# A change to a kernel

A Trainium2 kernel in Tile for eight cores. Each change is traced through the code before it is run; then its result is given, and at the end why.

## The inputs

From the reference program:

~~~python
kernel_name = 'mk_adj_preln_d4_adj_r2_9f3f6d'
~~~

The reference program's inputs, by name, type and shape, before any split over the cores:

~~~text
x: bfloat16 [8, 1024, 64]
adj: bfloat16 [1024, 1024]
L0_gnn_H: bfloat16 [1024, 64]
L0_gnn_W: bfloat16 [64, 64]
L0_gnn_W_ind: bfloat16 [64, 64]
L0_gnn_a_node: bfloat16 [64]
L0_gnn_a_gn: bfloat16 [64]
L0_gnn_a_ge: bfloat16 [64]
L0_gnn_fcW: bfloat16 [64, 128]
L0_gnn_fcb: bfloat16 [128]
L0_gnn_av: bfloat16 [128]
L1_gnn_W: bfloat16 [64, 64]
L1_gnn_a: bfloat16 [128]
L2_gnn_net_params: bfloat16 [8192]
L3_gnn_Wh: bfloat16 [8, 64, 128]
L3_gnn_bh: bfloat16 [8, 128]
L3_gnn_W_out: bfloat16 [1024, 64]
L3_gnn_b_out: bfloat16 [64]
~~~

## The kernel

This version passes the check below. Parts that the changes do not touch are left out, as marked.

~~~python
import ml_dtypes
import numpy as np
import concourse.bass as bass
import concourse.tile as tile
from concourse import mybir
from contextlib import ExitStack
F32 = mybir.dt.float32
BF = mybir.dt.bfloat16
I32 = mybir.dt.int32
I16 = mybir.dt.int16
ALU = mybir.AluOpType
ACT = mybir.ActivationFunctionType
# ... lines 13 to 17 left out
def bc(ap, n):
    return ap.unsqueeze(len(ap.shape)).broadcast_to(list(ap.shape) + [n])
def bmid(ap, n):
    return ap.unsqueeze(1).broadcast_to([ap.shape[0], n, ap.shape[1]])
def exact(tc, ins, c):
    nc = tc.nc
    V, S, G, T, D = nc.vector, nc.scalar, nc.gpsimd, nc.tensor, nc.sync
    xin, X, mine, adjT, idb, idf, wcat, fcb, fcbb = (c[k] for k in ("xin", "X", "mine", "adjT", "idb", "idf", "wcat", "fcb", "fcbb"))
    with ExitStack() as es:
        wp = es.enter_context(tc.sbuf_pool(name="xw", bufs=1))
# ... lines 28 to 43 left out
        V.tensor_copy(out=X[:], in_=xin[:])
# ... lines 45 to 66 left out
        def transp(src):
            ps = psB([64, 1024], BF)
            for t in range(8):
                T.transpose(ps[:, t * 128 : (t + 1) * 128], src[:, t, :], idb)
# ... lines 71 to 78 left out
        def adj_mul(rhs, ncol, evac):
            for tq in range(2):
# ... lines 81 to 85 left out
                evac(ps, slice(tq * 4, tq * 4 + 4))
# ... lines 87 to 90 left out
        def attend(score, vals, o):
            for t in range(8):
# ... lines 93 to 100 left out
                for tm in range(8):
                    T.transpose(ps[:, tm, :], pe[:, tm, :], idb)
                pT = sb2([128, 8, 128], BF, "pT")
                S.copy(out=pT[:], in_=ps[:])
                pso = psB([128, 64])
                for tm in range(8):
                    T.matmul(pso[:], lhsT=pT[:, tm, :], rhs=vals[:, tm, :], start=(tm == 0), stop=(tm == 7))
# ... lines 108 to 115 left out
        for t in range(8):
# ... lines 117 to 121 left out
            S.copy(out=hwi[:, t, 0:64], in_=ps[:, 66:130])
        ps = mm2(wcat[:, 65:66].broadcast_to([64, 64]), hT, 64)
        lg = sb([64, 1024], F32, "lg")
        S.copy(out=lg[:], in_=ps[:])
        V.scalar_tensor_tensor(out=lg[:], in0=lg[:], scalar=0.2, in1=lg[:], op0=ALU.mult, op1=ALU.max)
        mb = sb([64, 1024], F32, "mb")
        V.tensor_tensor(out=lg[:], in0=lg[:], in1=c["mT"], op=ALU.mult)
        V.tensor_scalar(out=mb[:], in0=c["mT"], scalar1=1.0e9, scalar2=-1.0e9, op0=ALU.mult, op1=ALU.add)
        V.tensor_tensor(out=lg[:], in0=lg[:], in1=mb[:], op=ALU.add)
        mx = sb([64, 1], F32, "mx")
        V.reduce_max(out=mx[:], in_=lg[:], axis=AX.X)
        V.tensor_scalar(out=mx[:], in0=mx[:], scalar1=-1.0, scalar2=None, op0=ALU.mult)
        al = sb([64, 1024], BF, "al")
        De = sb([64, 1], F32, "De")
        S.activation(out=al[:], in_=lg[:], func=ACT.Exp, bias=mx[:], accum_out=De[:])
        V.reciprocal(out=De[:], in_=De[:])
        ps = psB([128, 8, 64], BF)
        for t in range(8):
            T.transpose(ps[:, t, :], al[:, t * 128 : (t + 1) * 128], idb[:64, :64])
        aln = sb([128, 8, 64], BF, "aln")
        V.tensor_copy(out=aln[:], in_=ps[:])
        ps = psB([64, 64])
# ... lines 144 to 146 left out
        V.tensor_scalar(out=ha[:, 1, :], in0=ps[:], scalar1=De[:], scalar2=None, op0=ALU.mult)
        aggx = sb([64, 64], BF, "aggx")
        V.tensor_copy(out=aggx[:], in_=ha[:, 1, :])
        he = sb([64, 64], F32, "he")
        elu(ha[:, 0, :], ha[:, 1, :], he[:])
        ps = psB([64, 2, 64])
# ... lines 153 to 155 left out
        V.tensor_copy(out=haT[:], in_=ps[:])
        ps = psB([128, 64])
        T.matmul(ps[:], lhsT=c["fcW"][:], rhs=haT[:, 0, :], start=True, stop=True)
        th = sb([128, 64], BF, "th")
        S.activation(out=th[:], in_=ps[:], func=ACT.Tanh, bias=fcb[:, 0:1])
        ps = psB([64, 2])
# ... lines 162 to 164 left out
        V.tensor_copy(out=sg[:], in_=ps[:])
        ps = psB([128, 2, 64])
        for i in range(2):
            T.matmul(ps[:, i, :], lhsT=sg[:, i : i + 1].broadcast_to([64, 128]), rhs=idf[:64, :64], start=True, stop=True)
        sgb = sb([128, 2, 64], F32, "sgb")
        V.tensor_copy(out=sgb[:], in_=ps[:])
        cf = sb([128, 8, 64], F32, "cf")
        V.tensor_tensor(out=cf[:], in0=c["mk"], in1=bmid(sgb[:, 0, :], 8), op=ALU.mult)
        be = sb([128, 8, 64], F32, "be")
        V.tensor_scalar(out=be[:], in0=c["mk"], scalar1=1.0e9, scalar2=-1.0e9, op0=ALU.mult, op1=ALU.add)
        V.tensor_tensor(out=cf[:], in0=cf[:], in1=be[:], op=ALU.add)
        m8 = sb([128, 8], F32, "m8")
        V.reduce_max(out=m8[:], in_=cf[:], axis=AX.X)
        V.tensor_tensor(out=cf[:], in0=cf[:], in1=bc(m8[:], 64), op=ALU.subtract)
        S.activation(out=cf[:], in_=cf[:], func=ACT.Exp)
        V.reduce_sum(out=m8[:], in_=cf[:], axis=AX.X)
        V.reciprocal(out=m8[:], in_=m8[:])
        V.tensor_tensor(out=cf[:], in0=cf[:], in1=bc(m8[:], 64), op=ALU.mult)
        V.tensor_tensor(out=be[:], in0=bmid(sgb[:, 1, :], 8), in1=bc(gn[:], 64), op=ALU.add)
        S.activation(out=be[:], in_=be[:], func=ACT.Tanh, scale=0.5)
        V.tensor_scalar(out=be[:], in0=be[:], scalar1=0.5, scalar2=0.5, op0=ALU.mult, op1=ALU.add)
        pair = sb([128, 2, 8, 64], F32, "pair")
        V.memset(pair[:, 1], 0.0)
        for e in range(64):
            ps = psB([128, 64])
            T.matmul(ps[:], lhsT=idb[0:64, e : e + 1].broadcast_to([64, 128]), rhs=aggx[:], start=True, stop=True)
# ... lines 191 to 193 left out
            V.tensor_tensor(out=z[:], in0=hW[:], in1=bmid(ab[:], 8), op=ALU.subtract)
            V.tensor_tensor(out=z[:], in0=z[:], in1=bc(be[:, :, e], 64), op=ALU.mult)
            V.tensor_tensor(out=z[:], in0=z[:], in1=bmid(ab[:], 8), op=ALU.add)
# ... lines 197 to 207 left out
        V.tensor_copy(out=pb16[:], in_=pair[:])
# ... lines 209 to 218 left out
        V.tensor_tensor(out=ci[:], in0=s2[:, 0, :], in1=s2[:, 1, :], op=ALU.subtract)
        S.activation(out=ci[:], in_=ci[:], func=ACT.Tanh, scale=0.5)
        V.tensor_scalar(out=ci[:], in0=ci[:], scalar1=0.5, scalar2=0.5, op0=ALU.mult, op1=ALU.add)
        V.tensor_tensor(out=X[:], in0=X[:], in1=pair[:, 1], op=ALU.add)
        df = sb([128, 8, 64], F32, "df")
        V.tensor_tensor(out=df[:], in0=pair[:, 0], in1=pair[:, 1], op=ALU.subtract)
        V.tensor_tensor(out=df[:], in0=df[:], in1=bc(ci[:], 64), op=ALU.mult)
        V.tensor_tensor(out=X[:], in0=X[:], in1=df[:], op=ALU.add)
# ... lines 227 to 229 left out
        for t in range(8):
# ... lines 231 to 233 left out
            S.copy(out=wh[:, t, :], in_=ps[:, 0:64])
        ps = mm2(c["w1c"][:, 65:66].broadcast_to([64, 128]), hT)
        e2b = sb([128, 8, 128], F32, "e2b")
        S.copy(out=e2b[:].rearrange("p a b -> p (a b)"), in_=ps[:])
# ... lines 238 to 250 left out
        V.tensor_tensor(out=X[:], in0=X[:], in1=df[:], op=ALU.add)
# ... lines 252 to 268 left out
        V.tensor_copy(out=hT3[:], in_=transp(h)[:])
        h3 = sb([128, 8, 64], BF, "h3")
        V.tensor_copy(out=h3[:], in_=h[:])
# ... lines 272 to 282 left out
        for hd in range(8):
# ... lines 284 to 289 left out
            S.activation(out=catT[:, hd, :], in_=ps[:], func=ACT.Identity, bias=c["bhf"][:, hd : hd + 1])
            V.scalar_tensor_tensor(out=catT[:, hd, :], in0=catT[:, hd, :], scalar=0.01, in1=catT[:, hd, :], op0=ALU.mult, op1=ALU.max)
        h2 = sb([128, 8, 64], BF, "h2")
        ps = psB([128, 8, 64])
# ... lines 294 to 296 left out
        V.tensor_copy(out=h2[:], in_=ps[:])
        h2T = transp(h2)
        attend(scores(h2T, h2T), h2, o1)
        V.tensor_tensor(out=o1[:], in0=o1[:], in1=bmid(c["bof"][:], 8), op=ALU.add)
        V.scalar_tensor_tensor(out=o1[:], in0=o1[:], scalar=0.01, in1=o1[:], op0=ALU.mult, op1=ALU.max)
        V.tensor_tensor(out=mine[:], in0=X[:], in1=o1[:], op=ALU.add)
def kernel(tc, ins, outs):
    nc = tc.nc
    V, S, G, T, D = nc.vector, nc.scalar, nc.gpsimd, nc.tensor, nc.sync
    out = outs[0]
    with ExitStack() as es:
        cp = es.enter_context(tc.sbuf_pool(name="const", bufs=1))
        esW = es.enter_context(ExitStack())
        wp = esW.enter_context(tc.sbuf_pool(name="work", bufs=1))
# ... lines 311 to 326 left out
        S.dma_start(out=con[:], in_=c1[:, :])
        idb = con[:, 0:128]
        trib = con[:, 128:256]
        con2 = cp.tile([128, 2057], BF, name="con2")
        jdiag = con2[:, 2048:2056]
# ... lines 332 to 340 left out
        S.dma_start(out=wcat[:, 66:130], in_=ins["L0_gnn_W_ind"][:, :])
        S.dma_start(out=Hn[:], in_=ins["L0_gnn_H"].rearrange("(p t) e -> p t e", t=8))
# ... lines 343 to 347 left out
        G.dma_start(out=fcW[:], in_=ins["L0_gnn_fcW"][:, :])
        fcbb = cp.tile([128, 2], BF, name="fcbb")
        G.dma_start(out=fcbb[:, 0:1], in_=ins["L0_gnn_fcb"].rearrange("(p o) -> p o", o=1))
        G.dma_start(out=fcbb[:, 1:2], in_=ins["L0_gnn_av"].rearrange("(p o) -> p o", o=1))
# ... lines 352 to 361 left out
        bh8 = cp.tile([8, 128], BF, name="bh8")
        bo1 = cp.tile([1, 64], BF, name="bo1")
        for g2 in range(2):
            D.dma_start(out=wpad[g2 * 64 : (g2 + 1) * 64, g2], in_=ins["L3_gnn_Wh"].rearrange("h c d -> c h d"))
        D.dma_start(out=wo[:], in_=ins["L3_gnn_W_out"].rearrange("(h d) c -> d h c", h=8))
        D.dma_start(out=bh8[:], in_=ins["L3_gnn_bh"][:, :])
        D.dma_start(out=bo1[:], in_=ins["L3_gnn_b_out"].rearrange("(o c) -> o c", o=1))
        onesb = cp.tile([128, 128], BF, name="onesb")
        G.memset(onesb[:], 1.0)
        kc5 = cp.tile([128, K0 // 2], F32, name="kc5")
        for g2 in range(2):
            gr = slice(g2 * 64, g2 * 64 + 64)
            for i in range(K0 // 2):
                G.memset(kc5[gr, i : i + 1], float(2 * i + g2 + 1))
# ... lines 376 to 385 left out
        G.tensor_copy(out=idf[:], in_=idb)
        nidb = cp.tile([128, 128], BF, name="nidb")
        G.tensor_scalar(out=nidb[:], in0=idb, scalar1=-1.0, scalar2=None, op0=ALU.mult)
        zrow = cp.tile([1, 512], BF, name="zrow")
        G.memset(zrow[:], 0.0)
        X = cp.tile([128, 8, 64], F32, name="X")
        adjn_v = adjn[:].rearrange("p t (m s) -> p t s m", s=8)
        adjT = cp.tile([128, 8, 1024], BF, name="adjT")
        def center(src, dt, st=None):
            if st is None:
# ... lines 396 to 405 left out
            half_c(slice(0, 4))
            V.tensor_tensor(out=dd[:], in0=dd[:], in1=dd[:], op=ALU.mult)
            V.tensor_scalar(out=vv[:], in0=vv[:], scalar1=4.0 / 64, scalar2=4e-5, op0=ALU.mult, op1=ALU.add)
            half_c(slice(4, 8))
# ... lines 410 to 427 left out
        def norm_bound(ps, col, name):
            T.matmul(ps[:], lhsT=col.broadcast_to([64, 128]), rhs=col, start=True, stop=True)
            b = cp.tile([128, 1], F32, name=name)
            def first():
                V.tensor_scalar(out=b[:], in0=ps[:], scalar1=66.0, scalar2=None, op0=ALU.mult)
                G.tensor_tensor(out=b[:], in0=b[:], in1=half[:], op=ALU.pow)
            return b, first, lambda: V.tensor_scalar(out=b[:], in0=b[:], scalar1=-1.0, scalar2=None, op0=ALU.mult)
        def transp(pool, src, hf, o, E, relu=True):
            ps = pool([64, 512], BF)
            for i in range(4):
                T.transpose(ps[:, i * 128 : (i + 1) * 128], src[:, hf * 4 + i, :], idb)
            sl = slice(hf * 512, hf * 512 + 512)
            if E is S:
# ... lines 441 to 457 left out
        def psT(shape, dt=F32):
            return pt.tile(shape, dt, name="pst", tag="t")
        def psQ(shape, dt=F32):
            return pq.tile(shape, dt, name="psq_", tag="q")
        def adjT_mm(tm):
            ps = (psT if tm % 2 == 0 else psB)([128, 8, 128], BF)
            for t in range(8):
                T.transpose(ps[:, t, :], adjn_v[:, t, tm, :], idb)
            return ps
        def adjT_ev(tm, ps):
            (S.copy if tm % 2 == 0 else V.tensor_copy)(out=adjT[:, tm, :].rearrange("p (t n) -> p t n", t=8), in_=ps[:])
# ... lines 469 to 474 left out
        G.tensor_copy(out=wcat[:, 0:64], in_=w0[:])
        def warm(n):
            ps = psG([128, 512])
            for i in range(n):
                T.matmul(ps[:], lhsT=onesb[:], rhs=onesb[:].unsqueeze(1).broadcast_to([128, 4, 128]), start=True, stop=True)
        psw = psQ([64, 64], BF)
        T.transpose(psw[:], w0[:], idb[:64, :64])
# ... lines 482 to 485 left out
        V.tensor_copy(out=w0T[:], in_=psw[:])
        psw = psQ([64, 2])
        T.matmul(psw[:], lhsT=w0T[:], rhs=avec[:, 0:2], start=True, stop=True)
        V.tensor_copy(out=wcat[:, 64:66], in_=psw[:])
        transp(psB, xc, 1, hT, S)
        c0, c0_first, c0_neg = norm_bound(psT([128, 1]), wcat[:, 65:66], "c0")
# ... lines 492 to 495 left out
        rstd(
# ... lines 497 to 500 left out
            lambda: V.tensor_scalar(out=mk[:], in0=Hn[:].unsqueeze(2).broadcast_to([128, 8, 2, 64]), scalar1=0.0, scalar2=None, op0=ALU.is_gt),
# ... lines 502 to 510 left out
        tqs = [(slice(0, 3), 3), (slice(3, 6), 3), (slice(6, 8), 2)]
# ... lines 512 to 520 left out
        psm = [psT([128, 512], BF), psQ([128, 512], BF)]
        for c in range(2):
            for t in range(4):
                T.transpose(psm[c][:, t * 128 : (t + 1) * 128], mk[:, c * 4 + t].rearrange("p a e -> p (a e)"), idb)
            S.copy(out=mT[:, c * 512 : (c + 1) * 512], in_=psm[c][:])
        warm(1)
# ... lines 527 to 530 left out
        warm(1)
        V.scalar_tensor_tensor(out=sn[:], in0=gs[:, :, 1], scalar=0.2, in1=gs[:, :, 1], op0=ALU.mult, op1=ALU.max)
        S.activation(out=hww[:, :, 64], in_=sn[:], func=ACT.Exp, bias=c0[:])
        for (tt, n), ps in zip(tqs, pw_):
            V.tensor_tensor(out=hW[:, tt], in0=ps[:, :n, 0:64], in1=bc(y[:, tt], 64), op=ALU.mult)
            S.copy(out=hwi[:, tt, 0:64], in_=ps[:, :n, 66:130])
        V.tensor_tensor(out=hww[:, :, 0:64], in0=hW[:], in1=hww[:, :, 64:65].broadcast_to([128, 8, 64]), op=ALU.mult)
        ps = psB([128, 65])
# ... lines 539 to 541 left out
        def rank(c):
            cs = slice(c * 512, (c + 1) * 512)
# ... lines 544 to 546 left out
        warm(2)
        rank(0)
        D0 = wp.tile([128, 2], F32, name="D0")
        V.reciprocal(out=D0[:, 1:2], in_=ps[:, 64:65])
        ha = wp.tile([128, 2, 64], F32, name="ha")
        he = wp.tile([128, 64], F32, name="he")
        S.activation(out=he[:], in_=ps[:, 0:64], func=ACT.Exp, scale=D0[:, 1:2])
        S.activation(out=ha[:, 1, :], in_=ps[:, 0:64], func=ACT.Copy, scale=D0[:, 1:2])
        S.copy(out=D0[:, 0:1], in_=ps[:, 64:65])
        rank(1)
        V.tensor_scalar(out=he[:], in0=he[:], scalar1=1.0, scalar2=-1.0, op0=ALU.min, op1=ALU.add)
        V.tensor_tensor(out=ha[:, 0, :], in0=ha[:, 1, :], in1=he[:], op=ALU.max)
        for g2 in range(2):
            gr = slice(g2 * 64, g2 * 64 + 64)
            G.tensor_copy(out=aggx[gr, g2], in_=ha[gr, 1])
# ... lines 562 to 566 left out
        V.tensor_copy(out=haT[:], in_=psh[:])
        hwb = hWf[:].unsqueeze(1).broadcast_to([128, 2, 64, 8])
# ... lines 569 to 573 left out
        def slot_mm(k, ths=(0, 1)):
            if 0 in ths:
                kps[k] = psA([128, 8, 2, 64])
            for th in ths:
                hs = slice(th * 4, th * 4 + 4)
                T.matmul(kps[k][:, hs], lhsT=nidb[:], rhs=hW[:, hs].unsqueeze(2).broadcast_to([128, 4, 2, 64]), start=True, stop=False)
                for t in range(th * 4, th * 4 + 4):
                    T.matmul(kps[k][:, t].rearrange("p k f -> p (k f)"), lhsT=oh[:, k, t * 128 : (t + 1) * 128], rhs=aggx[:].rearrange("p k f -> p (k f)"), start=False, stop=(t % 4 == 3))
        def slot_ev(k):
            dk[k] = w2.tile([128, 2, 64, 8], BF, name="dk", tag="kx")
            S.copy(out=dk[k][:].rearrange("p k f t -> p t k f"), in_=kps[k][:])
        def slot_mix(k):
            bk = bmb[:, 2 * k : 2 * k + 2, :].unsqueeze(2).broadcast_to([128, 2, 64, 8])
            z[k] = w2.tile([128, 2, 64, 8], BF, name="hz", tag="hpe")
            V.tensor_tensor(out=z[k][:], in0=dk[k][:], in1=bk, op=ALU.mult)
            V.tensor_tensor(out=z[k][:], in0=z[k][:], in1=hwb, op=ALU.add)
            ez[k] = w2.tile([128, 2, 64, 8], BF, name="hez", tag="hpT")
            S.activation(out=ez[k][:], in_=z[k][:], func=ACT.Exp)
        def slot_elu(k):
            V.tensor_scalar(out=ez[k][:], in0=ez[k][:], scalar1=1.0, scalar2=-1.0, op0=ALU.min, op1=ALU.add)
            V.tensor_tensor(out=ez[k][:], in0=ez[k][:], in1=z[k][:], op=ALU.max)
            ck = cfb[:, 2 * k : 2 * k + 2, :].unsqueeze(2).broadcast_to([128, 2, 64, 8])
            ec[k] = w2.tile([128, 2, 64, 8], BF, name="hec", tag="hec")
            (V if k == L - 1 else G).tensor_tensor(out=ec[k][:], in0=ez[k][:], in1=ck, op=ALU.mult)
        def slot_sum(k):
            for i in range(2):
                T.matmul(psg[:], lhsT=idb, rhs=ec[k][:, i].rearrange("p f t -> p (f t)"), start=(k + i == 0), stop=(k + i == L))
        psb = psQ([128, 1])
        T.matmul(psb[:], lhsT=onesb[:], rhs=aab[:, 0:1], start=True, stop=True)
        pst = psB([128, 64])
        T.matmul(pst[:], lhsT=fcW[:], rhs=haT[:, 0, :], start=True, stop=True)
        th = wp.tile([128, 64], BF, name="th")
        S.activation(out=th[:], in_=pst[:], func=ACT.Tanh, bias=fcb[:, 0:1])
        for tt, n in tqs:
            S.copy(out=hWf[:, :, tt].rearrange("p f t -> p t f"), in_=hW[:, tt])
        pss = psB([128, 2])
        grs = [slice(g2 * 64, g2 * 64 + 64) for g2 in range(2)]
        for gr in grs:
            T.matmul(pss[gr, 1:2], lhsT=haT[:, 1, :], rhs=avec[:, 2:3], start=True, stop=True)
        V.tensor_scalar(out=nmx[:], in0=psb[:], scalar1=-1.0, scalar2=None, op0=ALU.mult)
        one_hot(1)
        for gr in grs:
            T.matmul(pss[gr, 0:1], lhsT=th[:], rhs=fcbb[:, 1:2], start=True, stop=True)
        slot_mm(0, (0,))
        sx = wp.tile([128, 3], BF, name="sx")
        V.tensor_copy(out=sx[:, 1:2], in_=pss[:, 1:2])
        one_hot(2)
        V.tensor_tensor(out=sx[:, 2:3], in0=pss[:, 1:2], in1=sx[:, 1:2], op=ALU.subtract)
        S.activation(out=sx[:, 0:1], in_=pss[:, 0:1], func=ACT.Exp, bias=nmx[:])
        one_hot(3)
        one_hot(4)
        psS = [psB([128, 8, L, 3]) for _ in grs]
        for i in range(L):
# ... lines 627 to 639 stand in the diff
        S.activation(out=be[:], in_=be[:], func=ACT.Tanh, scale=0.5)
        m8 = wp.tile([128, 8], F32, name="m8")
        V.reduce_sum(out=m8[:], in_=sc[:, :, :, 0], axis=AX.X)
        m8r = wp.tile([128, 8], F32, name="m8r")
        V.reciprocal(out=m8r[:], in_=m8[:])
        V.tensor_scalar(out=bmb[:].rearrange("p k t -> p t k"), in0=be[:], scalar1=-0.5, scalar2=0.5, op0=ALU.mult, op1=ALU.add)
        V.tensor_tensor(out=cfb[:].rearrange("p k t -> p t k"), in0=sc[:, :, :, 0], in1=bc(m8r[:], K0), op=ALU.mult)
        G.tensor_tensor(out=hwi[:, :, 0:64], in0=hwi[:, :, 0:64], in1=bc(y[:], 64), op=ALU.mult)
        ok = cp.tile([128, 8], F32, name="ok")
        fm = cp.tile([128, 4], F32, name="fm")
        G.memset(ok[:], 1.0)
        G.memset(fm[:], 0.0)
        lim = cp.tile([128, 2], F32, name="lim")
        G.memset(lim[:, 0:1], -float(K0))
        G.memset(lim[:, 1:2], -16.0)
        G.memset(wpad[0:64, 1], 0.0)
        G.memset(wpad[64:128, 0], 0.0)
        dsum = wp.tile([128, 8], F32, name="dsum")
        asq = wp.tile([128, 8], F32, name="asq")
        junk = wp.tile([128, 1024], BF, name="junk")
        code = wp.tile([128, 1024], BF, name="code", tag="code")
        anyb = wp.tile([128, 1024], BF, name="anyb", tag="idp")
        rkk = wp.tile([128, 1024], BF, name="rkk", tag="rkk")
        gat = wp.tile([128, 16, 1024], BF, name="gat")
        negN = wp.tile([128, 8, 1024], BF, name="negN")
        cops = {}
        def squares(ts):
            for t in ts:
                S.activation(out=junk[:], in_=adjn[:, t, :], func=ACT.Square, accum_out=asq[:, t : t + 1])
        def negs(ts):
            for t in ts:
                G.tensor_scalar(out=negN[:, t, :], in0=adjn[:, t, :], scalar1=-NEG, scalar2=NEG, op0=ALU.mult, op1=ALU.add)
        def code_mm(jh, jis):
            if jis.start == 0:
                cops[jh] = (psQ, psT)[jh]([128, 4, 128])
            for ji in jis:
                for t in range(8):
                    T.matmul(cops[jh][:, ji, :], lhsT=adjn_v[:, t, jh * 4 + ji, :], rhs=idp[:, t, :], start=(t == 0), stop=(t == 7))
            if jis.stop == 4:
                S.copy(out=code[:, jh * 512 : (jh + 1) * 512], in_=cops[jh][:].rearrange("p a b -> p (a b)"))
        def gats(E, ss):
            for s in ss:
                E.tensor_scalar(out=gat[:, s, :], in0=rkk[:], scalar1=float(s + 1), scalar2=None, op0=ALU.is_equal)
        def adj_mul(rhs, ncol, evac, lt=adjT):
            pss = []
            for tq in range(2):
# ... lines 686 to 690 left out
                if evac is None:
# ... lines 692 to 697 left out
        def ev0(ps, t0, nt):
            tt = slice(t0, t0 + nt)
# ... lines 700 to 704 left out
        for k in range(L):
            if k == 0:
                psw1, psw2 = psQ([64, 2]), psB([64, 64], BF)
                T.matmul(psw1[:], lhsT=w1[:], rhs=a1[:], start=True, stop=True)
                T.transpose(psw2[:], w1[:], idb[:64, :64])
            if k == 1:
                nT, nT_first, nT_neg = norm_bound(psQ([128, 1]), w1c[:, 65:66], "nT")
            if k + 1 < L:
                slot_ev(k + 1)
                tps = [adjT_mm(2 * k), adjT_mm(2 * k + 1)]
            if k + 2 < L:
                slot_mm(k + 2)
# ... lines 717 to 748 left out
        V.tensor_copy(out=pair[:, 1, 0:4], in_=pgv[:, 0:4])
        S.copy(out=pair[:, 1, 4:8], in_=pgv[:, 4:8])
        pTs_ = [w2.tile([64, 1024], BF, name=f"pT{i}", tag="hT") for i in range(2)]
        transp(psQ, pair[:, 0], 0, pTs_[0], S, False)
# ... lines 753 to 755 left out
        transp(psQ, pair[:, 1], 1, pTs_[1], V, False)
        G.tensor_tensor(out=X[:], in0=xin[:], in1=pair[:, 1], op=ALU.add)
# ... lines 758 to 763 left out
        bhf = cp.tile([128, 8], F32, name="bhf")
        bhb = cp.tile([128, 8], BF, name="bhb")
        cbo = cp.tile([128, 1], F32, name="cbo")
        bof = cp.tile([128, 64], F32, name="bof")
        for i in range(2):
            for c in range(2):
                cs = slice(c * 512, (c + 1) * 512)
# ... lines 771 to 773 left out
        V.tensor_scalar(out=anyb[:], in0=code[:], scalar1=1.0, scalar2=None, op0=ALU.min)
        df = wp.tile([128, 8, 64], F32, name="df", tag="s2b")
        V.tensor_tensor(out=df[:], in0=pair[:, 0], in1=pair[:, 1], op=ALU.subtract)
        V.tensor_scalar(out=df[:], in0=df[:], scalar1=0.5, scalar2=None, op0=ALU.mult)
        V.tensor_tensor(out=X[:], in0=X[:], in1=df[:], op=ALU.add)
# ... lines 779 to 781 left out
        ps = psT([128, 8])
        for t in range(8):
            for i in range(2):
                T.matmul(ps[:, t : t + 1], lhsT=thp[:, i, t * 128 : (t + 1) * 128], rhs=fcbb[:, 1:2] if i == 0 else aab[:, 1:2], start=(i == 0), stop=(i == 1))
        warm(7)
        ci = wp.tile([128, 8], F32, name="ci")
        S.activation(out=ci[:], in_=ps[:], func=ACT.Tanh, scale=0.5)
        for c in range(2):
            cs = slice(c * 512, (c + 1) * 512)
            V.scalar_tensor_tensor(out=rkk[:, cs], in0=psr[:, c], scalar=1.0, in1=anyb[:, cs], op0=ALU.add, op1=ALU.mult)
        hf = slice(5, 8)
        G.tensor_tensor(out=df[:, hf], in0=df[:, hf], in1=bc(ci[:, hf], 64), op=ALU.mult)
        G.tensor_tensor(out=X[:, hf], in0=X[:, hf], in1=df[:, hf], op=ALU.add)
        hf = slice(0, 5)
        V.tensor_tensor(out=df[:, hf], in0=df[:, hf], in1=bc(ci[:, hf], 64), op=ALU.mult)
        V.tensor_tensor(out=X[:, hf], in0=X[:, hf], in1=df[:, hf], op=ALU.add)
        xc, y, rstd = center(X, BF)
        negs(range(3, 8))
        hT = w2.tile([64, 1024], BF, name="hT1", tag="hT")
        transp(psB, xc, 0, hT, S)
        transp(psB, xc, 1, hT, S)
        rstd()
        whn = cp.tile([128, 8, 65], BF, name="whn")
        ev = cp.tile([128, 8, 2], F32, name="ev")
        pws = []
        for tq in range(2):
            ps = psB([128, 4, 66])
            for i in range(4):
                t = tq * 4 + i
                T.matmul(ps[:, i, :], lhsT=hT[:, t * 128 : (t + 1) * 128], rhs=w1c[:], start=True, stop=True)
            V.tensor_tensor(out=ev[:, tq * 4 : tq * 4 + 4, :], in0=ps[:, :, 64:66], in1=bc(y[:, tq * 4 : tq * 4 + 4], 2), op=ALU.mult)
            pws.append(ps)
        Rn = cp.tile([128, 8], BF, name="Rn")
        S.activation(out=Rn[:], in_=ev[:, :, 0], func=ACT.Exp, scale=-0.8, bias=nTs[:, 0:1])
        Bj = wp.tile([128, 2, 8], F32, name="Bj")
        S.activation(out=Bj[:, 1, :], in_=ev[:, :, 1], func=ACT.Exp, scale=0.2, bias=nTs[:, 1:2])
        S.activation(out=Bj[:, 0, :], in_=ev[:, :, 1], func=ACT.Exp, scale=0.8, bias=nTs[:, 0:1])
        yB = wp.tile([128, 8], F32, name="yB")
        V.tensor_tensor(out=yB[:], in0=y[:], in1=Bj[:, 1, :], op=ALU.mult)
        S.copy(out=whn[:, :, 64], in_=Bj[:, 1, :])
        def whn_mul(tq):
            tt = slice(tq * 4, tq * 4 + 4)
            V.tensor_tensor(out=whn[:, tt, 0:64], in0=pws[tq][:, :, 0:64], in1=bc(yB[:, tt], 64), op=ALU.mult)
        Ar = wp.tile([128, 8, 512], BF, name="Ar", tag="k8")[:, 0:2]
        for hf in range(2):
            ps = psT([128, 512]) if hf == 0 else psQ([128, 512])
            for t in range(4):
                T.matmul(ps[:, t * 128 : (t + 1) * 128], lhsT=Rn[:, hf * 4 + t : hf * 4 + t + 1].broadcast_to([128, 128]), rhs=idb, start=True, stop=True)
            if hf == 0:
                whn_mul(0)
            (S.copy if hf == 0 else V.tensor_copy)(out=Ar[:, hf], in_=ps[:])
        tg = wp.tile([128, 1024], BF, name="tg")
        gb = cp.tile([128, 3], F32, name="gb")
        def gat_act(s):
            G.memset(gb[:, s : s + 1], -float(s + 1))
            S.activation(out=tg[:], in_=rkk[:], func=ACT.Abs, bias=gb[:, s : s + 1])
            S.activation(out=gat[:, s, :], in_=tg[:], func=ACT.Relu, scale=-1.0, bias=1.0)
        neg1 = cp.tile([128, 1], F32, name="neg1")
        G.memset(neg1[:], -1.0)
        S.activation(out=X[:], in_=X[:], func=ACT.Identity, bias=neg1[:])
        Pm = wp.tile([128, 8, 1024], BF, name="Pm", tag="p20")
        psP = [psB([128, 4, 65]) for _ in range(2)]
        for q in range(2):
            T.matmul(psP[q][:].rearrange("p a b -> p (a b)"), lhsT=onesb[0:1, :], rhs=zrow[:, 0:260], start=True, stop=False)
        for tm in range(8):
            V.tensor_scalar(out=Pm[:, tm, :], in0=Ar.rearrange("p a b -> p (a b)"), scalar1=Bj[:, 0, tm : tm + 1], scalar2=None, op0=ALU.max)
            if tm == 2:
                whn_mul(1)
            E = G if tm in (0, 1, 2) else V
            E.tensor_tensor(out=Pm[:, tm, :], in0=Pm[:, tm, :], in1=adjT[:, tm, :], op=ALU.mult)
        def acc(tm):
            for t in range(8):
                T.matmul(psP[t // 4][:, t % 4, :], lhsT=Pm[:, tm, t * 128 : (t + 1) * 128], rhs=whn[:, tm, :], start=False, stop=(tm == 2 and t % 4 == 3))
        wT = wp.tile([128, 8, 128], BF, name="wT")
        psw = psQ([128, 8, 128], BF)
        for hd in range(8):
            for g2 in range(2):
# ... lines 859 to 864 stand in the diff
        psw = psT([128, 8, 64])
        for hd in range(8):
            T.matmul(psw[:, hd, :], lhsT=wT[:, hd, :], rhs=wT[:, hd, 0:64], start=True, stop=True)
        for g2 in range(2):
            S.activation(out=Gbd[g2 * 64 : (g2 + 1) * 64, :, g2, :], in_=psw[g2 * 64 : (g2 + 1) * 64], func=ACT.Copy, scale=-1.0)
        acc(4)
        psw = psQ([128, 8, 64])
        for hd in range(8):
            T.matmul(psw[:, hd, :], lhsT=wT[:, hd, :], rhs=wo[:, hd, :], start=True, stop=True)
        for g2 in range(2):
# ... lines 875 to 889 stand in the diff
        warm(14)
        gats(V, range(3, 4))
        o1 = wp.tile([128, 8, 64], F32, name="o1")
        ez1 = wp.tile([128, 8, 64], F32, name="ez1", tag="s2b")
        D1 = wp.tile([128, 8], F32, name="D1")
        dmn = wp.tile([128, 8], F32, name="dmn")
        st2 = w2.tile([128, 8, 6], F32, name="ln_st", tag="ln_st")
        for tq in range(2):
            tt = slice(tq * 4, tq * 4 + 4)
            V.reciprocal(out=dg[:, tt], in_=psP[tq][:, :, 64])
            V.tensor_tensor(out=o1[:, tt, :], in0=psP[tq][:, :, 0:64], in1=bc(dg[:, tt], 64), op=ALU.mult)
            S.activation(out=ez1[:, tt, :], in_=o1[:, tt, :], func=ACT.Exp)
        for tq in range(2):
            tt = slice(tq * 4, tq * 4 + 4)
            V.scalar_tensor_tensor(out=X[:, tt, :], in0=o1[:, tt, :], scalar=0.0, in1=X[:, tt, :], op0=ALU.max, op1=ALU.add)
        for tq in range(2):
            tt = slice(tq * 4, tq * 4 + 4)
# ... lines 907 to 928 stand in the diff
        transp(psB, xc, 1, zT, S)
        warm(2)
        rstd()
        zw = w2.tile([128, 8, 64], BF, name="zw", tag="zw")
        for tq in range(2):
            ps = psB([128, 4, 64])
            for i in range(4):
                t = tq * 4 + i
                T.matmul(ps[:, i, :], lhsT=zT[:, t * 128 : (t + 1) * 128], rhs=w2g[:, 0, :], start=True, stop=True)
# ... lines 938 to 944 stand in the diff
        G.tensor_copy(out=wo2[:, :, 1, :], in_=wo[:])
        Si = wp.tile([128, 8, 16, 8], BF, name="Si")
        G.tensor_copy(out=Si[:], in_=idb.rearrange("p (g i) -> p i g", i=8).unsqueeze(3).broadcast_to([128, 8, 16, 8]))
        pwr = cp.tile([128, 1], I16, name="pwr")
        G.tensor_copy(out=pwr[:], in_=con2[:, 2056:2057])
        def evz(ps, t0, nt):
            if t0 == 0:
                S.activation(out=zn[:, 0:4], in_=ps[:], func=ACT.Relu)
            else:
                V.tensor_scalar(out=zn[:, 4:8], in0=ps[:], scalar1=0.0, scalar2=None, op0=ALU.max)
        adj_mul(zw, 64, evz)
        zT = w2.tile([64, 1024], BF, name="zT2", tag="hT")
        transp(psB, zn, 0, zT, S, False)
        transp(psB, zn, 1, zT, V, False)
        zw = w2.tile([128, 8, 64], BF, name="zw", tag="zw")
        for tq in range(2):
            ps = psB([128, 4, 64])
            for i in range(4):
                t = tq * 4 + i
                T.matmul(ps[:, i, :], lhsT=zT[:, t * 128 : (t + 1) * 128], rhs=w2g[:, 1, :], start=True, stop=True)
            tt = slice(tq * 4, tq * 4 + 4)
            if tq == 0:
                S.copy(out=zw[:, tt], in_=ps[:])
# ... lines 968 to 984 stand in the diff
        for hd in range(8):
            for g2 in range(2):
# ... lines 987 to 998 stand in the diff
        Qbd = qq.rearrange("p (q g h t) -> p q g h t", q=64, g=2, h=8)
        qz = qq.rearrange("p (q g r) -> p q g r", q=64, g=2)
        G.memset(qz[0:64, :, 1, :], 0.0)
        G.memset(qz[64:128, :, 0, :], 0.0)
        esA.close()
        esB = ExitStack()
        pk = esB.enter_context(tc.psum_pool(name="pk", bufs=2))
        pS = esB.enter_context(tc.psum_pool(name="pS", bufs=2))
        pN = esB.enter_context(tc.psum_pool(name="pN", bufs=1))
        pT = esB.enter_context(tc.psum_pool(name="pT", bufs=1))
        pU = esB.enter_context(tc.psum_pool(name="pU", bufs=1))
        p2 = esB.enter_context(tc.psum_pool(name="p2", bufs=1))
        order = ExitStack()
        order.enter_context(tc.manual_schedule(engines={ET.PE, ET.DVE, ET.Activation}))
        hT = w2.tile([128, 8, 64], BF, name="hT3", tag="hT")
        for hf, pool, tag in ((0, pT, "t"), (1, p2, "h2")):
            ps = pool.tile([128, 4, 64], BF, name="psT", tag=tag)
            for t in range(4):
                for g2 in range(2):
                    gs_ = slice(g2 * 64, g2 * 64 + 64)
                    T.transpose(ps[gs_, t, :], h[gs_, hf * 4 + t, :], idb[gs_, gs_])
            if hf == 0:
                S.copy(out=hT[:, 0:4], in_=ps[:])
            else:
# ... lines 1023 to 1035 stand in the diff
                for i in range(4):
                    T.matmul(mps[c][:, i], lhsT=Si[:, c * 4 + i].rearrange("p g t -> p (g t)"), rhs=kc[:], start=True, stop=True)
                S.copy(out=kb[:, c * 4 : c * 4 + 4], in_=mps[c][:])
        def mask2():
            for c in range(2):
                cs = slice(c * 4, c * 4 + 4)
                V.tensor_tensor(out=kb[:, cs], in0=kb[:, cs], in1=pwr[:].unsqueeze(2).broadcast_to([128, 4, 128]), op=ALU.bitwise_and)
                V.tensor_scalar(out=MB[:, cs], in0=kb[:, cs], scalar1=0.0, scalar2=-NEG, op0=ALU.is_equal, op1=ALU.mult)
        def q_mm(pool, tag, qh, hp):
            ps = pool.tile([128, 2, 8, 32], F32, name="psq", tag=tag)
            for i in range(2):
                T.matmul(ps[:, i], lhsT=Gbd[:, 2 * hp + i].rearrange("p a c -> p (a c)"), rhs=hT[:, :, qh * 32 : qh * 32 + 32], start=True, stop=True)
            return ps
        def q_ev(ps, qh, hp):
            qs, hs = slice(qh * 32, qh * 32 + 32), slice(2 * hp, 2 * hp + 2)
# ... lines 1051 to 1057 stand in the diff
                mask1()
        mask2()
        order.close()
        UT = wp.tile([128, 32, 2, 8, 8], BF, name="UT", tag="k8")
        gv = gat[:].rearrange("m s (j g q) -> m j g s q", j=8, g=2)
        rmx = cp.tile([128, 64], F32, name="rmx")
        ph2l = []
        h2T = cp.tile([64, 1024], BF, name="h2T")
        h2v = h2T[:].rearrange("c (t g q pp) -> c pp q g t", t=8, g=2, pp=2)
        def cat_in(v, hd, pool, tag):
            ps = pool.tile([128, 2, 2, 128], F32, name="psc", tag=tag)
            for i in range(2):
                for pp in range(2):
                    T.matmul(ps[:, i, pp], lhsT=wpad[:, pp, hd + i, :], rhs=UT[:, v * 8 : v * 8 + 8, :, hd + i, :], start=True, stop=True)
            return ps
        def cat_relu(ps, hd, E):
            ct = w2.tile([128, 2, 2, 128], BF, name="ct", tag="ct")
            for i in range(2):
                if E is V:
                    V.tensor_scalar(out=ct[:, i], in0=ps[:, i], scalar1=bhf[:, hd + i : hd + i + 1], scalar2=0.0, op0=ALU.add, op1=ALU.max)
                else:
                    S.activation(out=ct[:, i], in_=ps[:, i], func=ACT.Relu, bias=bhf[:, hd + i : hd + i + 1])
            return ct
        def cat_out(v, hd, ct):
            if not ph2l:
                ph2l.append(p2.tile([128, 512], F32, name="ph2", tag="h2"))
            po = ph2l[0][:, v * 128 : v * 128 + 128]
            for i in range(2):
                T.matmul(po, lhsT=Mp[:, hd + i].rearrange("p a c -> p (a c)"), rhs=UT[:, v * 8 : v * 8 + 8, :, hd + i, :], start=(hd + i == 0), stop=False)
                for pp in range(2):
                    T.matmul(po, lhsT=wo2[:, hd + i, 1 - pp : 3 - pp].rearrange("p a c -> p (a c)"), rhs=ct[:, i, pp], start=False, stop=(hd + i == 7 and pp == 1))
            if hd == 6:
                pv = po.rearrange("c (q g t) -> c q g t", q=8, g=2)
                S.activation(out=h2v[:, 0, v * 8 : v * 8 + 8], in_=pv[0:64], func=ACT.Identity, scale=0.99, bias=cbo[0:64])
                V.tensor_scalar(out=h2v[:, 1, v * 8 : v * 8 + 8], in0=pv[64:128], scalar1=0.99, scalar2=cbo[64:128], op0=ALU.mult, op1=ALU.add)
        kxs, kns, pes, pTl, kps = {}, {}, {}, {}, {}
        def gather(B, hf, out=True):
            if hf == 0:
                kxs[B] = w2.tile([128, 8, 128], BF, name="kx", tag="kx")
            q0 = B * 8 + hf * 4
            ps = pk.tile([128, 8, 16, 4], F32, name="psk", tag="k")
            for j in range(8):
                for g2 in range(2):
                    T.matmul(ps[g2 * 64 : (g2 + 1) * 64, j], lhsT=h[:, j, :], rhs=gv[:, j, g2, :, q0 : q0 + 4], start=True, stop=True)
            kps[B, hf] = ps
            if out:
                gather_out(B, hf)
        def gather_out(B, hf):
            S.copy(out=kxs[B][:, hf * 4 : hf * 4 + 4].rearrange("p q (s j) -> p q s j", j=8), in_=kps[B, hf][:].rearrange("p j s q -> p q s j"))
        def score(B, hf):
            ps = pS.tile([128, 4, 128], F32, name="pss", tag="s")
            T.matmul(ps[:], lhsT=sel[:, B], rhs=MB[:, hf * 4 : hf * 4 + 4, :], start=True, stop=False)
            for ii in range(4):
                i = hf * 4 + ii
                T.matmul(ps[:, ii, :], lhsT=Qbd[:, B * 8 + i].rearrange("p g h t -> p (g h t)"), rhs=kxs[B][:, i, :], start=False, stop=(ii == 3))
            V.tensor_reduce(out=rmx[:, B * 8 + hf * 4 : B * 8 + hf * 4 + 4], in_=ps[:], axis=AX.X, op=ALU.min)
            return ps
        def expo(B, hf, ps):
            if hf == 0:
                pes[B] = w2.tile([128, 8, 128], BF, name="hpe", tag="hpe")
                Dhs[B] = w2.tile([128, 2, 8], F32, name="Dh", tag="Dh")
            for ii in range(4):
                i = hf * 4 + ii
                S.activation(out=pes[B][:, i], in_=ps[:, ii], func=ACT.Exp, scale=-1.0, bias=rmx[:, B * 8 + i : B * 8 + i + 1], accum_out=Dhs[B][:, 0, i : i + 1])
        def normal(B, hf):
            hs = slice(hf * 4, hf * 4 + 4)
            V.reciprocal(out=Dhs[B][:, 1, hs], in_=Dhs[B][:, 0, hs])
            G.tensor_tensor(out=pes[B][:, hs], in0=pes[B][:, hs], in1=bc(Dhs[B][:, 1, hs], 128), op=ALU.mult)
        def flip(B, hf):
            if hf == 0:
                psTs[B] = pT.tile([128, 8, 128], BF, name="pst", tag="t")
            for i in range(hf * 4, hf * 4 + 4):
                T.transpose(psTs[B][:, i, :], pes[B][:, i, :], idb)
        def attend(B):
            psu = pU.tile([128, 4, 2, 64], F32, name="psu", tag="u")
            for i in range(8):
                for g2 in range(2):
                    T.matmul(psu[(i % 2) * 64 : (i % 2) * 64 + 64, i // 2, g2, :], lhsT=kns[B][:, i, g2, :], rhs=pTl[B][:, i, g2 * 64 : (g2 + 1) * 64], start=True, stop=True)
            V.tensor_copy(out=UT[:, B * 4 : B * 4 + 4].rearrange("p q g h t -> p (q g h t)"), in_=psu[:].rearrange("p q g r -> p (q g r)"))
        Dhs, psTs = {}, {}
        with tc.manual_schedule(engines={ET.PE, ET.DVE, ET.Activation}):
            gather(0, 0)
            gather(0, 1)
            late = None
            for B in range(9):
                v, c0 = (B - 3) // 2, 0 if B % 2 else 4
# ... lines 1144 to 1151 stand in the diff
                    cat_out(*late)
                    late = None
                if B >= 3:
                    ct = cat_relu(cat_in(v, c0, pk, "k"), c0, S)
                if B < 7:
                    gather(B + 1, 0, False)
                if B < 8:
                    pss.append(score(B, 1))
                if B > 0:
                    flip(B - 1, 0)
                if B < 8:
                    psn = pN.tile([128, 8, 128], BF, name="psn", tag="n")
                    for i in range(8):
                        T.transpose(psn[:, i, :], kxs[B][:, i, :], idb)
                    kns[B] = w2.tile([128, 8, 2, 64], BF, name="kxn", tag="kxn")
                    V.tensor_copy(out=kns[B][:].rearrange("p q g f -> p q (g f)"), in_=psn[:])
                    expo(B, 0, pss[0])
                    normal(B, 0)
                if B < 7:
                    gather_out(B + 1, 0)
                if B > 0:
                    flip(B - 1, 1)
                    pTl[B - 1] = w2.tile([128, 8, 128], BF, name="hpT", tag="hpT")
                    V.tensor_copy(out=pTl[B - 1][:], in_=psTs[B - 1][:])
                if B < 7:
                    gather(B + 1, 1)
                if B >= 3:
                    cat_out(v, c0, ct)
                    late = (v, c0 + 2, cat_relu(cat_in(v, c0 + 2, pk, "k"), c0 + 2, V))
                if B > 0:
                    attend(B - 1)
                if B < 8:
                    expo(B, 1, pss[1])
            cat_out(*late)
            cps = [cat_in(3, 0, pS, "s"), cat_in(3, 2, pS, "s"), cat_in(3, 4, pk, "k")]
            ct = cat_relu(cps[0], 0, V)
            ct2 = cat_relu(cps[1], 2, S)
            cat_out(3, 0, ct)
            cps.append(cat_in(3, 6, pS, "s"))
            cat_out(3, 2, ct2)
            ct = cat_relu(cps[2], 4, V)
            ct2 = cat_relu(cps[3], 6, S)
            cat_out(3, 4, ct)
            cat_out(3, 6, ct2)
# ... lines 1196 to 1199 left out
        pT = esD.enter_context(tc.psum_pool(name="pT2", bufs=2))
        pU = esD.enter_context(tc.psum_pool(name="pU2", bufs=2))
        h2 = cp.tile([128, 8, 65], BF, name="h2")
        G.memset(h2[:, :, 64:65], 1.0)
        ps = pU.tile([128, 8, 64], BF, name="psh", tag="u")
        for t in range(8):
            T.transpose(ps[:, t, :], h2T[:, t * 128 : (t + 1) * 128], idb[:64, :64])
        V.tensor_tensor(out=h2[:, :, 0:64], in0=ps[:], in1=bmid(bof[:], 8), op=ALU.add)
# ... lines 1208 to 1211 left out
        for t in range(8):
# ... lines 1213 to 1220 left out
            psT_ = pT.tile([128, 8, 128], BF, name="pst2", tag="t")
            for tm in range(8):
                T.transpose(psT_[:, tm, :], pe[:, tm, :], idb)
            pTs = w2.tile([128, 8, 128], BF, name="opT", tag="hpT")
            if t in (1, 3, 6):
                S.copy(out=pTs[:], in_=psT_[:])
# ... lines 1227 to 1230 left out
            for tm in range(8):
                T.matmul(pso[:, t % 4, :], lhsT=pTs[:, tm, :], rhs=h2[:, tm, :], start=(tm == 0), stop=(tm == 7))
            if t % 4 == 3:
                tt = slice(t - 3, t + 1)
# ... lines 1235 to 1265 left out
        with tc.If(flag != 0, preferred_fallthrough_block=False):
            exact(tc, ins, dict(xin=xin, X=X, mine=mine, adjT=adjT, idb=idb, idf=idf, wcat=wcat, avec=avec, fcW=fcW, fcbb=fcbb, fcb=fcb, mk=mk[:, :, 0, :], mT=mT[0:64], w1c=w1c, w2g=w2g, w3=wpad[0:64, 0], wo=wo, Gt=Gbd[0:64, :, 0], bhf=bhf, bof=bof))
# ... lines 1268 to 1273 left out
~~~

## The check

Each version is built for the chip and then run in the instruction-level simulator with its race detector on. The run must end, and the outputs must be finite and agree with the reference within bounds. A version can fail by a data race, a semaphore race, a deadlock, NaN or inf, wrong values, a read of memory that it has not written, or a refusal by the build. The simulator fills memory that was never written with NaN and refuses most reads of bytes that still belong to an earlier tile. Tile gives a tile its slot at its first write; tiles of one tag take their slots in the order in which the code first writes them, while other ready work may be reordered; a deadlock over slots is found when the kernel is built. The race detector takes semaphore waits and drains, with what follows from them, as order. Queue order serves between TensorE's matmuls and transposes, except in the row-tile case below; on another engine it does not order a compute instruction's write after an earlier compute instruction's read, whatever the distance. It also counts as data races, when nothing orders them, two engines on one PSUM bank and 32-partition quadrant, reads included; two matmuls from different row tiles of one tiling mode into one bank and quadrant; and two Pool instructions in which different Q7 cores both read or both write the same 16 partitions, the cores being counted from each operand's start partition. A wait on an engine's compute instruction covers its earlier compute instructions. Most reads of SBUF or PSUM bytes last written under another tensor's name are refused, padding included.

## Change 1, to the kernel above

~~~diff
--- before.py
+++ after.py
@@ -627,13 +627,13 @@
             for g2, gr in enumerate(grs):
                 for t in range(8):
                     T.matmul(psS[g2][:, t, i, :], lhsT=oh[gr, i, t * 128 : (t + 1) * 128], rhs=sx[gr, :], start=True, stop=True)
-        slot_mm(0, (1,))
-        slot_ev(0)
-        slot_mm(1)
         sc = wp.tile([128, 8, K0, 3], F32, name="sc")
         scv = sc[:].rearrange("p t (i g) c -> p t i g c", g=2)
         V.tensor_copy(out=scv[:, :, :, 0], in_=psS[0][:])
         S.copy(out=scv[:, :, :, 1], in_=psS[1][:])
+        slot_mm(0, (1,))
+        slot_ev(0)
+        slot_mm(1)
         be = wp.tile([128, 8, K0], F32, name="be")
         V.tensor_tensor(out=be[:], in0=sc[:, :, :, 1], in1=bc(gs[:, :, 0], K0), op=ALU.add)
         V.tensor_tensor(out=be[:], in0=be[:], in1=sc[:, :, :, 2], op=ALU.add)
@@ -859,6 +859,7 @@
                 T.transpose(psw[:, hd, g2 * 64 : (g2 + 1) * 64], wpad[0:64, 0, hd, :], idb[:64, :64])
         S.copy(out=wT[:], in_=psw[:])
         warm(4)
+        gat_act(0)
         acc(3)
         warm(1)
         acc(0)
@@ -875,15 +876,6 @@
             S.activation(out=Mp[g2 * 64 : (g2 + 1) * 64, :, g2, :], in_=psw[g2 * 64 : (g2 + 1) * 64], func=ACT.Copy, scale=0.01 / 0.99)
         acc(5)
         acc(1)
-        psw = psT([128, 8], BF)
-        T.transpose(psw[:], bh8[:], idb[:8, :8])
-        S.copy(out=bhf[:], in_=psw[:])
-        S.copy(out=bhb[:], in_=psw[:])
-        psw = psQ([128, 64])
-        T.matmul(psw[:], lhsT=onesb[0:1, :], rhs=bo1[:], start=True, stop=True)
-        S.copy(out=bof[:], in_=psw[:])
-        gat_act(0)
-        gat_act(1)
         acc(6)
         acc(7)
         acc(2)
@@ -907,22 +899,34 @@
             V.scalar_tensor_tensor(out=X[:, tt, :], in0=ez1[:, tt, :], scalar=1.0, in1=X[:, tt, :], op0=ALU.min, op1=ALU.add)
             for t in range(tq * 4, tq * 4 + 4):
                 V.bn_stats(out=st2[:, t, :], in_=X[:, t, :])
+        psw = psT([128, 8], BF)
+        T.transpose(psw[:], bh8[:], idb[:8, :8])
+        S.copy(out=bhf[:], in_=psw[:])
+        S.copy(out=bhb[:], in_=psw[:])
+        psw = psQ([128, 64])
+        T.matmul(psw[:], lhsT=onesb[0:1, :], rhs=bo1[:], start=True, stop=True)
+        S.copy(out=bof[:], in_=psw[:])
         gkv = gat[:].rearrange("m s (j g) -> m g (s j)", j=8)
         cdv = code[:].rearrange("m (j g) -> m g j", j=8)
         wjm = wp.tile([128, 128, 8], BF, name="wjm", tag="idp")
-        wjs = {"g": 0}
-        def wj(n):
-            for g in range(wjs["g"], wjs["g"] + n):
-                gh, gi = g // 64, g % 64
-                if gi == 0:
-                    wjs[gh] = (psQ, psT)[gh]([128, 64, 8])
-                T.matmul(wjs[gh][:, gi, :], lhsT=gkv[:, g], rhs=cdv[:, g], start=True, stop=True)
-            wjs["g"] += n
-        def wj_ev(gh):
-            S.copy(out=wjm[:, gh * 64 : gh * 64 + 64, :], in_=wjs[gh][:])
-            G.tensor_tensor(out=wjm[:, gh * 64 : gh * 64 + 64, :], in0=wjm[:, gh * 64 : gh * 64 + 64, :], in1=bmid(jdiag, 64), op=ALU.mult)
+        wjs = {}
+        def wj(n, ps=None, first=0):
+            wjs["ps"] = psQ([128, 2, 32, 8]) if ps is None else ps
+            for g2 in range(2):
+                for gi in range(32):
+                    g = g2 * 64 + first * 8 + gi
+                    T.matmul(wjs["ps"][:, g2, gi, :], lhsT=gkv[:, g], rhs=cdv[:, g], start=True, stop=True)
+        wjv = wjm[:].rearrange("k (a b) j -> k a b j", a=2)
+        def wj_ev(E=None, first=0):
+            o = wjv[:, :, first * 8 : first * 8 + 32]
+            jb = jdiag.unsqueeze(1).unsqueeze(1).broadcast_to([128, 2, 32, 8])
+            if E is V:
+                V.tensor_tensor(out=o, in0=wjs["ps"][:], in1=jb, op=ALU.mult)
+            else:
+                S.copy(out=o, in_=wjs["ps"][:])
+                G.tensor_tensor(out=o, in0=o, in1=jb, op=ALU.mult)
+        gat_act(1)
         gat_act(2)
-        squares(range(0, 1))
         xc, y, rstd = center(X, BF, st2)
         zT = w2.tile([64, 1024], BF, name="hT2", tag="hT")
         transp(psB, xc, 0, zT, S)
@@ -938,7 +942,7 @@
             tt = slice(tq * 4, tq * 4 + 4)
             V.tensor_tensor(out=zw[:, tt], in0=ps[:], in1=bc(y[:, tt], 64), op=ALU.mult)
         warm(2)
-        squares(range(1, 4))
+        squares(range(0, 3))
         zn = w2.tile([128, 8, 64], BF, name="zn", tag="zw")
         gats(V, range(4, 10))
         G.memset(wo2[:], 0.0)
@@ -968,17 +972,15 @@
             else:
                 V.tensor_copy(out=zw[:, tt], in_=ps[:])
         gats(V, range(10, 16))
-        squares(range(4, 8))
+        squares(range(3, 7))
         def ev2(ps, t0, nt):
             V.scalar_tensor_tensor(out=X[:, t0 : t0 + nt, :], in0=ps[:], scalar=0.0, in1=X[:, t0 : t0 + nt, :], op0=ALU.max, op1=ALU.add)
         adj_mul(zw, 64, ev2)
         V.reciprocal(out=D1[:], in_=dg[:])
-        def wj_half():
-            for n in (11, 11, 11, 11, 10, 10):
-                wj(n)
-                warm(1)
-        wj_half()
-        wj_ev(0)
+        wj(64)
+        wj_ev()
+        warm(5)
+        squares(range(7, 8))
         S.activation(out=junk[:], in_=rk[:], func=ACT.Relu, bias=lim[:, 0:1], accum_out=fm[:, 0:1])
         S.activation(out=junk[:], in_=rkk[:], func=ACT.Relu, bias=lim[:, 1:2], accum_out=fm[:, 1:2])
         psw = psB([128, 1])
@@ -987,12 +989,10 @@
                 T.matmul(psw[:], lhsT=wo2[:, hd, g2 : g2 + 2].rearrange("p a c -> p (a c)"), rhs=bhb[:, hd : hd + 1], start=(hd == 0 and g2 == 0), stop=(hd == 7 and g2 == 1))
         S.activation(out=cbo[:], in_=psw[:], func=ACT.Copy, scale=0.01)
         xc, y, rstd = center(X, F32)
-        wj_half()
         rstd()
         h = w2.tile([128, 8, 64], BF, name="ln_h", tag="ln_h")
         for hf in (slice(0, 4), slice(4, 8)):
             V.scalar_tensor_tensor(out=h[:, hf], in0=xc[:, hf], scalar=0.0, in1=bc(y[:, hf], 64), op0=ALU.max, op1=ALU.mult)
-        V.tensor_tensor(out=wjm[:, 64:128, :], in0=wjs[1][:], in1=bmid(jdiag, 64), op=ALU.mult)
         order.close()
         qq = wp.tile([128, 8, 1024], BF, name="qq", tag="p20")
         qq = qq[:].rearrange("p a b -> p (a b)")
@@ -1023,13 +1023,18 @@
                 V.tensor_copy(out=hT[:, 4:8], in_=ps[:])
         MB = wp.tile([128, 8, 128], BF, name="MB")
         kc = wp.tile([128, 128], BF, name="kc")
+        G.memset(kc[:], 0.0)
         kb = wp.tile([128, 8, 128], I16, name="kb", tag="code")
         mps = {}
-        def mask0():
-            ps = pT.tile([128, 128], F32, name="psc", tag="t")
-            for j in range(8):
-                T.matmul(ps[:], lhsT=wjm[:, :, j], rhs=idb, start=(j == 0), stop=(j == 7))
-            S.copy(out=kc[:], in_=ps[:])
+        def mask0(pool, tag, first):
+            ps = pool.tile([128, 128], F32, name="psc", tag=tag)
+            for g2 in range(2):
+                gr = slice(g2 * 64 + first * 8, g2 * 64 + first * 8 + 32)
+                for j in range(8):
+                    T.matmul(ps[gr], lhsT=wjm[:, gr, j], rhs=idb, start=(j == 0), stop=(j == 7))
+            for g2 in range(2):
+                gr = slice(g2 * 64 + first * 8, g2 * 64 + first * 8 + 32)
+                S.copy(out=kc[gr], in_=ps[gr])
         def mask1():
             for c in range(2):
                 mps[c] = pk.tile([128, 4, 128], F32, name="psm", tag="k")
@@ -1051,7 +1056,7 @@
             S.copy(out=Qbd[0:64, qs, 0, hs, :], in_=ps[0:64].rearrange("p h t q -> p q h t"))
             V.tensor_copy(out=Qbd[64:128, qs, 1, hs, :], in_=ps[64:128].rearrange("p h t q -> p q h t"))
         qps = [q_mm(*a, 0, hp) for hp, a in enumerate([(pS, "s"), (pS, "s"), (pU, "u"), (pN, "n")])]
-        mask0()
+        mask0(p2, "h2", 0)
         for hp in range(4):
             q_ev(qps[hp], 0, hp)
             if hp == 1:
@@ -1144,8 +1149,15 @@
                 if B < 8:
                     pss = [score(B, 0)]
                 if B < 3:
-                    for hp in ((0, 1), (2,), (3,))[B]:
+                    for hp in ((0, 1, 2), (3,), ())[B]:
                         q_ev(q_mm(p2, "h2", 1, hp), 1, hp)
+                if B == 1:
+                    wj(64, p2.tile([128, 2, 32, 8], F32, name="pwj", tag="h2"), 4)
+                    wj_ev(V, 4)
+                if B == 2:
+                    mask0(p2, "h2", 4)
+                    mask1()
+                    mask2()
                 if B > 0:
                     normal(B - 1, 1)
                 if late:
~~~

### Trace

**Step 1, the hunks.**
- Hunk 1 moves `slot_mm(0, (1,))`, `slot_ev(0)` and `slot_mm(1)` below the two copies into `sc`. It touches `kps`, `dk` and the `psS` banks.
- Hunk 2 puts `gat_act(0)` after `warm(4)`.
- Hunk 3 removes the `bhf`/`bhb`/`bof` block and both `gat_act` calls from between `acc(1)` and `acc(6)`.
- Hunk 4 puts that block after the `bn_stats` loop and rewrites `wj`/`wj_ev`. One PSUM tile is now `[128, 2, 32, 8]`, and `first` selects the half. `gat_act(1)` moves here and `squares(range(0, 1))` goes.
- Hunks 5 and 6 re-slice `squares` and replace the `wj_half` run with `wj(64)`, `wj_ev()`, `warm(5)`.
- Hunk 7 drops the second `wj_half()` and the V product into `wjm[:, 64:128, :]`.
- Hunk 8 zeroes `kc` on G and makes `mask0` take a pool, a tag and a half.
- Hunk 9 calls `mask0(p2, "h2", 0)`.
- Hunk 10 reshapes the late `q_ev` schedule. At B == 1 it runs `wj(64, ..., 4)` and `wj_ev(V, 4)`; at B == 2 it runs `mask0(p2, "h2", 4)`, `mask1()` and `mask2()`.

**Step 2, hunk 1.** `S.copy(out=scv[:, :, :, 1], in_=psS[1][:])` and the V copy read the two `psS` tiles, which are written by the matmuls just above. `slot_mm(0, (1,))` uses `kps[0]`, opened by `slot_mm(0, (0,))`, and the two matmul groups keep their relative order. `slot_ev(0)` still follows both parts of slot 0. The number of `psA` slots is left out, but the order within that tag is unchanged. The move delays work and alters no operand.

**Step 3, moved gat_act and bias block.** `gat_act(0)` reads `rkk`, written earlier by `V.scalar_tensor_tensor(out=rkk[:, cs], ...)` for c = 0 and 1. `tg` and `gb` are allocated before the call. `bhf` is next read in `cat_relu`, `bhb` in the `cbo` matmul, and both come after hunk 4 in code order. `bof` is read for `h2` near the end. Every reader still follows its writer.

**Step 4, squares.** The ranges are now 0–2, 3–6 and 7. Together they cover columns 0 to 7 of `asq` once each. This closes on the count.

**Step 5, indices of the halved wj.** With first = 0, g2 = 0 gives g = 0..31 and g2 = 1 gives 64..95. With first = 4, g is 32..63 and 96..127. The union is all 128. `wjv[:, :, first * 8 : first * 8 + 32]` selects the same columns b = 0..31 or 32..63 of each a. The tile is 2·32·8 = 512 fp32 = 2 KiB, one bank, and each matmul writes 8 columns. `gat` slices 0 to 15 are all written before the first `wj(64)`: 0 to 2 by `gat_act`, 3 to 15 by `gats`. The parameter `n` goes unused, harmlessly.

**Step 6, mask0 halves.** With first = 0, `gr` is 0:32 and 64:96; with first = 4 it is 32:64 and 96:128. `lhsT=wjm[:, gr, j]` is [128, 32], and the output starts at 0, 32, 64 or 96, which are legal column tiles. Only the half already written is read. Does `mask1` read unwritten `kc` rows in its first run? `G.memset(kc[:], 0.0)` writes all of `kc`, so no NaN comes from there. `score(B, ...)` takes query groups B·8 and up, so blocks 0 to 3 need q below 32, which the first half supplies. Block 3 follows the second `mask2` and blocks 4 to 7 need the second half. The split in time is consistent on values.

**Step 7, who else owns the bytes of `code`?** The second `wj` runs inside the B loop and reads `rhs=cdv[:, g]`, where `cdv = code[:].rearrange(...)`. The allocation is `code = wp.tile([128, 1024], BF, name="code", tag="code")`. `wp` is `tc.sbuf_pool(name="work", bufs=1)`, so the tag has one slot of 2048 B per partition. The diff keeps, as context, `kb = wp.tile([128, 8, 128], I16, name="kb", tag="code")`, also 2048 B, in that same single slot. Is `kb` written before the last read of `code`?

The order in code is: `mask0(p2, "h2", 0)`; then in the `hp` loop, at hp == 1, `mask1()`, whose `S.copy(out=kb[:, c * 4 : c * 4 + 4], in_=mps[c][:])` is `kb`'s first write; then `mask2()`; `order.close()`; the B loop; and at B == 1 `wj(64, p2.tile(...), 4)`, which reads `code`. Before the change the last `wj_half()` stood before `order.close()` and the `qq` allocation, so `code` was finished by then. Now it is not.

**Step 8, the wait that follows.** Tile gives `kb` its slot at its first write, and that slot is free only once every accessor of `code` has run. The accessors now include the 64 matmuls at B == 1. So `kb`'s first S.copy waits for those matmuls.

Can the matmuls go first? Both stretches are under `tc.manual_schedule(engines={ET.PE, ET.DVE, ET.Activation})`, each under its own, so PE, DVE and Activation follow code order within each stretch. In PE order, B = 0 comes first: `pss = [score(B, 0)]` issues `T.matmul(ps[:], lhsT=sel[:, B], rhs=MB[:, hf * 4 : hf * 4 + 4, :], ...)`. `MB` is written by `mask2` from `kb`: `V.tensor_scalar(out=MB[:, cs], in0=kb[:, cs], ...)`. The chain is:
- `kb` copy (ACT) waits for `wj` at B == 1 (PE);
- that `wj` stands behind `score(0, 0)` on PE;
- `score(0, 0)` waits for `MB` (DVE);
- `MB` waits for `kb`.

This is a closed ring.

**Step 9, could another slot or name save it?** No printed line changes the tag of either tile or the pool's `bufs`. Renaming `cdv` does not help, since it is a view of `code`. `gat` and `jdiag` have no such second tenant in the printed lines; the hazard is on `code` alone.

**Step 10, remaining places.** The `h2` tag in `p2` (one slot) takes the late `q_mm` tiles, `pwj`, `psc` and later `ph2l` in code order; each is evacuated before the next, and `cat_out` starts only at B >= 3. The second `mask1` uses `pk` tag `k` with two slots between gathers. `kps[2, 0]` is not yet made at that point of B == 2, and `gather_out(2, 1)` ran in trip 1, so the slots come free. No fault is found here.

**Step 11, weighing.** Indices, banks and values of the split hold. The late read of `code` after `kb` takes its only slot makes a cycle fixed by the manual order, so it is certain on every schedule and is met when the kernel is built, before any simulated value. A stale read would require the slot to change hands early, which the release rule prevents. The forecast is a deadlock over the `code` slot.

Verdict before the run: it deadlocks (chance of passing: 4 in 100).

### Result

The version deadlocked.

~~~text
concourse.bass_interp.DeadlockException: Deadlock detected!
Tile psk_1701 (needed by I-1702, InstMatmult from kernel.py::1106) is waiting for a slot of tag 'k' of pool 'pk' (bufs=2); all of that tag's slots are held by psm_1674, psm_1680.
Tile kb_1638 (needed by I-1679, InstTensorCopy from kernel.py::1043) is waiting for a slot of tag 'code' of pool 'work' (bufs=1); all of that tag's slots are held by code_499.
If the tiles on a line above must be live at the same time, raise bufs= for their tag or give some of them another tag.
Core 0, ins I-1685, InstTensorCopy from kernel.py::1043 deadlocked waiting for instruction I-1679, InstTensorCopy from kernel.py::1043 to start in instruction I-1685
Core 0, ins I-1686, InstTensorCopy from kernel.py::1056 deadlocked waiting for instruction I-1685, InstTensorCopy from kernel.py::1043 to start in instruction I-1686
Core 0, ins I-1687, InstTensorCopy from kernel.py::1057 deadlocked waiting for instruction I-1686, InstTensorCopy from kernel.py::1056 to complete in instruction I-1687
Core 0, ins I-1688, InstTensorCopy from kernel.py::1056 deadlocked waiting for instruction I-1686, InstTensorCopy from kernel.py::1056 to start in instruction I-1688
Core 0, ins I-1689, InstTensorCopy from kernel.py::1057 deadlocked waiting for instruction I-1688, InstTensorCopy from kernel.py::1056 to complete in instruction I-1689
Core 0, ins I-1689, InstTensorCopy from kernel.py::1057 deadlocked waiting for instruction I-1687, InstTensorCopy from kernel.py::1057 to start in instruction I-1689
Core 0, ins I-1690, InstTensorTensor from kernel.py::1047 deadlocked waiting for instruction I-1679, InstTensorCopy from kernel.py::1043 to complete in instruction I-1690
Core 0, ins I-1690, InstTensorTensor from kernel.py::1047 deadlocked waiting for instruction I-1689, InstTensorCopy from kernel.py::1057 to start in instruction I-1690
[cut]
~~~

## Trying a fix

Steps 7 and 8 found this: kb_1638 waits at line 1043 for the single 'code' slot held by code_499; psm_1674 and psm_1680 back up behind it. The repair needs another slot: `tg` matches kb's 2048 bytes and is last read, in print, by `gat_act(2)`.

~~~diff
--- before.py
+++ after.py
@@ -831,5 +831,5 @@
                 whn_mul(0)
             (S.copy if hf == 0 else V.tensor_copy)(out=Ar[:, hf], in_=ps[:])
-        tg = wp.tile([128, 1024], BF, name="tg")
+        tg = wp.tile([128, 1024], BF, name="tg", tag="tg")
         gb = cp.tile([128, 3], F32, name="gb")
         def gat_act(s):
@@ -1025,5 +1025,5 @@
         kc = wp.tile([128, 128], BF, name="kc")
         G.memset(kc[:], 0.0)
-        kb = wp.tile([128, 8, 128], I16, name="kb", tag="code")
+        kb = wp.tile([128, 8, 128], I16, name="kb", tag="tg")
         mps = {}
         def mask0(pool, tag, first):
~~~

The first `kb` copy now waits only for finished activations on `tg`, so `mask2` can fill `MB` and both `psm` tiles drain before the gathers. `code` stays live for `wj` at B == 1, and no bytes are added. The risks are a left-out later use of `tg`, and a second fault in the late `mask1` or the halved `mask0` that the deadlock hid. The printed order of the `h2` and `k` slots speaks against the latter. Chance of passing: 85 in 100.

The patched version passed the check.

The run confirms that the cycle is gone and that the late `wj`, the halved `mask0` and the second `mask1` pass the check; the patched version was not run on a chip. The patch cures the fault for the check and gives up no part of the change. "waits only for finished activations on `tg`" is too narrow: the first `kb` copy also waits for its own matmuls into `mps`. Steps 7 and 8 found the wait for the `code` slot; that the two `psm` tiles are held behind it comes from the message. That no left-out line uses `tg` later was a guess. A tag of its own for `kb` would be another mend, not run here, if 2048 more bytes per partition are free.

## Why change 1 failed

A tile takes its slot at its first write, as the check's text says, and the slot passes on only after the earlier tile's last access, which is how Tile releases a tile. Before the change the sharing of tag `code` was safe, because the last `wj_half()` stood before the first `mask1()`.

On a chip. The build stops while the instructions are being ordered, so no program exists and nothing reaches a chip.

The trace in hindsight. Steps 7 and 8 decided it, naming the slot, the first write and the late reader.

Step 8 is right that TensorE meets B = 0 before B = 1, but TensorE stops before it reaches `score(0, 0)`. In the printed code `gather(0, 0)` and `gather(0, 1)` come before the loop. The message shows a TensorE tile of tag `k` waiting, so TensorE is stopped at one of these gathers, ahead of `score(0, 0)`. The cycle that the message shows starts at the same `kb` copy but closes through the slots of tag `k`, which the `psm` tiles hold until they are copied into `kb`, and not through `MB`.

Step 10's statement that `kps[2, 0]` is not yet made at that point of B == 2 is false: `gather(B + 1, 0, False)` makes it at B == 1 and `gather_out(B + 1, 0)` empties it in the same trip. The tile not yet made is `kps[3, 0]`, and the conclusion that the slots come free there stands.

Steps 5 and 6, on indices and halves, agree with the patched version, which keeps those lines and passes.

To carry over. When a change moves a read of a tile to a later point under a manual schedule, list every other tile of its tag and compare that read with their first writes. With bufs=1, a read placed after the next tenant's first write closes a cycle when that read, or anything ahead of it on its engine, waits, directly or through other engines, for that write.
